# A change to a kernel

A Trainium2 kernel in raw Bass. Each change is traced through the code before it is run; then its result is given, and at the end why.

## The inputs

The reference program's inputs, by name, type and shape:

~~~text
x: float32 [3125, 128]
src: int32 [100000]
dst: int32 [100000]
edge_type_8: int32 [100000]
L0_gnn_W1: float32 [128, 128]
L0_gnn_b1: float32 [128]
L0_gnn_g1: float32 [128]
L0_gnn_beta1: float32 [128]
L0_gnn_W2: float32 [128, 128]
L0_gnn_b2: float32 [128]
L0_gnn_g2: float32 [128]
L0_gnn_beta2: float32 [128]
L0_gnn_W3: float32 [128, 128]
L0_gnn_b3: float32 [128]
L0_gnn_g3: float32 [128]
L0_gnn_beta3: float32 [128]
L1_gnn_W: float32 [128, 128]
L1_gnn_b: float32 [128]
L2_gnn_eps: float32 [1]
L2_gnn_W1: float32 [128, 128]
L2_gnn_b1: float32 [128]
L2_gnn_g1: float32 [128]
L2_gnn_beta1: float32 [128]
L2_gnn_W2: float32 [128, 128]
L2_gnn_b2: float32 [128]
L2_gnn_g2: float32 [128]
L2_gnn_beta2: float32 [128]
L3_gnn_W1: float32 [8, 128, 256]
L3_gnn_root1: float32 [128, 256]
L3_gnn_b1: float32 [256]
L3_gnn_W2: float32 [8, 256, 128]
L3_gnn_root2: float32 [256, 128]
L3_gnn_b2: float32 [128]
~~~

## The kernel

This version passes the check below. Parts that the changes do not touch are left out, as marked.

~~~python
from contextlib import ExitStack
import concourse.bass as bass
from concourse import mybir
ALU = mybir.AluOpType
ACT = mybir.ActivationFunctionType
AX = mybir.AxisListType
F32 = mybir.dt.float32
F16 = mybir.dt.float16
I32 = mybir.dt.int32
U32 = mybir.dt.uint32
P = 128
EPS = 1e-5
REL = 8
WA, WA_LOG2 = 16, 4
WR, WR_LOG2 = 64, 6
REGS = 32
# ... lines 17 to 23 stand in the diff
class Mark:
    def __init__(self, sem):
        self.sem, self.n = sem, 0
    def up(self, by=1):
        self.n += by
        return self.n
# ... lines 30 to 47 left out
def gnn_stack(nc, io, out):
    N, D = io["x"].shape
    E = io["src"].shape[0]
    NB = -(-N // P)
    NP = NB * P
    FULL = N // P
    TAILN = N - FULL * P
    T = -(-E // P)
    TB = -(-T // P)
    TFULL = (E // P) // P
    TROWS = E // P - TFULL * P
    TREST = E - (E // P) * P
    TLAST = T - TFULL * P
# ... lines 61 to 66 stand in the diff
    NCH = -(-NP // CH)
    chunk = [(c * CH, min(CH, NP - c * CH)) for c in range(NCH)]
    quads = [range(b, min(b + 4, NB)) for b in range(0, NB, 4)]
    NQ = len(quads)
    G = WR * REL // P
    GN = P // REL
    NW4 = NB * P // WR
    WPB = P // WR
    RR = REL + 1
    GB = WPB * G
    ctx = ExitStack()
    with ctx:
        def sem(name):
            return ctx.enter_context(nc.semaphore(name))
        def sb(name, shape, dt, where=None):
            return (where or ctx).enter_context(nc.sbuf_tensor(name, shape, dt))
# ... lines 83 to 88 stand in the diff
        ones_row = sb("ones_row", [1, P], F32)
        xres = sb("xres", [P, NB, D], F32)
        zT = sb("zT", [P, NP], F32)
        znode = zT[:, :].rearrange("p (b d) -> p b d", d=D)
        stats = sb("stats", [P, NB, 6], F32)
        mv = sb("mv", [P, NB, 2], F32)
        rstd = sb("rstd", [P, NB], F32)
        root = sb("root", [P, 2, NB], F32)
        nmr = sb("nmr", [P, NB], F32)
# ... lines 98 to 103 stand in the diff
        scr_c = nc.dram_tensor("scr_code", [P, JR], F32, kind="Internal").ap()
        table1 = nc.dram_tensor("table1", [NP, 2 * D], F16, kind="Internal").ap()
        table2 = nc.dram_tensor("table2", [NP * REL, 2 * D], F16, kind="Internal").ap()
# ... lines 107 to 115 left out
        def carve(shape, dt=F32):
            n = 1
            for k in shape[1:]:
                n *= k
            v = flat[0:shape[0], carved[0]:carved[0] + n]
            carved[0] += n
            shape = list(shape)
            if dt == F16:
                shape[-1] *= 2
            if dt != F32:
                v = v.bitcast(dt)
            if len(shape) == 3:
                v = v.rearrange("p (a b) -> p a b", b=shape[2])
            if len(shape) == 4:
                v = v.rearrange("p (a b c) -> p a b c", b=shape[2], c=shape[3])
            assert carved[0] <= NB * NP // 2
            return v
# ... lines 133 to 142 left out
        steps = carve([P, JA])
        steps16 = carve([P, JA // 2 + 1], F16)
        ends = carve([P, 4, TB])
        span = carve([P, 4, TB])
        tcol = carve([P, TB])
        tmp_i = carve([P, TB], I32)
        v_i = carve([P, 2, TB, P], I32)
        S_LO, S_HI, TYPE, D_LO, D_HI, TILE = 0, 1, 2, (3, 5), (4, 6), 7
        piece = carve([P, 8, TB, P // 2], F16)
        NPICK = 5
        pick = carve([P, 2 * NPICK, CH // 2], F16)
        exp_f = carve([P, 6, CH])
# ... lines 155 to 166 stand in the diff
        NC = NB * WA
        NG_LO = -(-JA // LG)
        own = ExitStack()
        iota = sb("iota", [P, NC], F16, own)
        minus_iota = sb("minus_iota", [P, P], F16, own)
        lo_hot = sb("lo_hot", [P, NLO, LG, P], F16, own)
        hi_hot = sb("hi_hot", [P, NHI, NC], F16, own)
        own.close()
        dense = ExitStack()
        split = sb("split", [P, NB, 2, D], F16, dense)
        hT = split[:, :, :, :].rearrange("p b s d -> p (b s d)").bitcast(F32)
        weights = sb("weights", [P, 7, D], F32, dense)
        deg = sb("deg", [P, NB], F32, dense)
        dinv = sb("dinv", [P, NB], F32, dense)
        W_NAMES = ["L0_gnn_W1", "L0_gnn_W2", "L0_gnn_W3", "L1_gnn_W", "L2_gnn_W1", "L2_gnn_W2"]
        WT = {name: weights[:, k, :] for k, name in enumerate(W_NAMES)}
# ... lines 183 to 198 stand in the diff
        w1_r = w1.rearrange("p (r o) -> p r o", o=H)
        w2_r = w2.rearrange("p (h r d) -> p h r d", r=RR, d=D)
        ones_all = carve([P, P])
        parts = carve([P, 2, REL * 2, D // 2], F16)
        w1p = sb("w1p", [P, 2, RR, H], F16, rel)
# ... lines 204 to 209 stand in the diff
        scales = sb("scales", [P, 2, 4], F32, rel)
        unscale = sb("unscale", [P, 8], F32, rel)
# ... lines 212 to 217 stand in the diff
        root_out = znode
        PRODUCTS = ((1, 0), (0, 1), (0, 0))
        W2C = REL * D
        assert W2C == 2 * CH
        x_in, param_in, prev_in, plan_out, weight_in = (
            sem(n) for n in ("x_in", "param_in", "prev_in", "plan_out", "weight_in"))
        tab_in = [sem(f"tab_in{i}") for i in range(3)]
        list_in, l3_in, table1_out, final_out = (sem(n) for n in ("list_in", "l3_in", "table1_out", "final_out"))
        table2_out = [sem(f"table2_out{i}") for i in range(2)]
        gathered = [sem(f"gathered{i}") for i in range(NG)]
        PARAMS = 16 * (len(ROW_NAMES) + len(COL_NAMES) + HB + 1)
        const_set, cleared, own_dve, own_act, own_pool = (
            sem(n) for n in ("const_set", "cleared", "own_dve", "own_act", "own_pool"))
        ends_set, picked_abs, picked_hot, picked, sums_read, rows_set, planned = (
            sem(n) for n in ("ends_set", "picked_abs", "picked_hot", "picked", "sums_read", "rows_set", "planned"))
        iotas_set, till_set, till_sum, ends_row, words_set, weight_set, gates_set, gate, pad_zero = (
            sem(n) for n in ("iotas_set", "till_set", "till_sum", "ends_row", "words_set", "weight_set", "gates_set", "gate",
                             "pad_zero"))
        low_pool, low_dve, high, crossed, evicted, window_free, selfed = (
            sem(n) for n in ("low_pool", "low_dve", "high", "crossed", "evicted", "window_free", "selfed"))
        turned = [sem(f"turned{t}") for t in range(2)]
        back_act = [sem(f"back_act{t}") for t in range(2)]
        back_dve = [sem(f"back_dve{t}") for t in range(2)]
        counted = [sem(f"counted{t}") for t in range(2)]
        degree_read = [sem(f"degree_read{t}") for t in range(2)]
        var_set, root_set, x_top, x_max = (sem(n) for n in ("var_set", "root_set", "x_top", "x_max"))
        pre_split, split_hi, split_lo, summed, z_act, projected, proj_read, normed, norm_act, norm_dve = (
            sem(n) for n in ("pre_split", "split_hi", "split_lo", "summed", "z_act", "projected", "proj_read",
                             "normed", "norm_act", "norm_dve"))
        w_turned, w_set, eps_set = (sem(n) for n in ("w_turned", "w_set", "eps_set"))
# ... lines 248 to 256 stand in the diff
            sem(n) for n in ("hid_sum", "hid_relu", "hid_high", "hid_low", "tab_sum", "root_sum", "tab_high", "tab_low",
# ... lines 258 to 263 stand in the diff
        NREL = len(PICKS) - NADJ
        SUMS_OF = ({0: [S_LO], 1: [S_HI], 2: [D_LO[0], D_HI[0]], 3: [TILE]},
# ... lines 266 to 308 left out
        def _(e):
# ... lines 310 to 328 left out
            least = e.alloc_register("least_free")
# ... lines 330 to 342 left out
            e.dma_start(index[:, :, :], scr_i).then_inc(list_in, 16)
            e.dma_start(code_r[:, :], scr_c).then_inc(list_in, 16)
            e.dma_start(win[:, :], scr_w).then_inc(list_in, 16)
            e.dma_start(w1_r[:, 0:REL, :], io["L3_gnn_W1"].rearrange("r k o -> k r o")).then_inc(l3_in, 16)
            e.dma_start(w1_r[:, REL, :], io["L3_gnn_root1"]).then_inc(l3_in, 16)
            for h in range(HB):
                e.dma_start(w2_r[:, h, 0:REL, :],
                            io["L3_gnn_W2"][:, h * P:h * P + P, :].rearrange("r k o -> k r o")).then_inc(l3_in, 16)
            e.dma_start(w2_r[:, :, REL, :], io["L3_gnn_root2"].rearrange("(h k) o -> k h o", k=P)).then_inc(l3_in, 16)
            for i, quad in enumerate(quads):
                q0, q1 = quad[0], quad[-1] + 1
# ... lines 354 to 364 stand in the diff
                n_act += sum(final_by_act(b) for b in quad)
                n_dve += sum(not final_by_act(b) for b in quad)
# ... lines 367 to 371 left out
                else:
                    if q0 < FULL:
                        e.dma_start(out[q0 * P:FULL * P, :].rearrange("(b p) d -> p b d", p=P),
                                    xres[:, q0:FULL, :]).then_inc(final_out, 16)
                    e.dma_start(out[FULL * P:N, :], xres[0:TAILN, FULL, :]).then_inc(final_out, 16)
# ... lines 377 to 388 stand in the diff
                    rws = P if b < TFULL else TLAST
                    np_ = c * TB + b
# ... lines 391 to 394 left out
                    for i, kinds in SUMS_OF[k].items():
                        for q in kinds:
                            m = e.matmul(bank[4 * side + i][:, 0:n], piece[0:rws, q, b, :], pick[0:rws, 2 * s + 1, 0:n],
# ... lines 398 to 400 left out
            words = [e.alloc_register(f"banks_of{i}") for i in range(WORDS)]
            e.wait_ge(words_set, 1)
            for j in range(JA):
# ... lines 404 to 413 left out
                word = e.snap(words[w % WORDS], min_val=0, max_val=NWIN ** FIELDS - 1)
# ... lines 415 to 499 left out
            e.transpose(bank[7][:, 0:P], WT["L1_gnn_W"], ident[:, :]).then_inc(w_turned, 1)
# ... lines 501 to 509 left out
            for b in range(NB):
                m = e.transpose(bank[b // 4 % 7][:, b % 4 * P:b % 4 * P + P], cur[:, b * P:b * P + P], ident[:, :])
                if b % 4 == 3 or b == NB - 1:
# ... lines 513 to 530 stand in the diff
            starts = [0, RR, 14, 16, 24]
            bits = {starts[i] + p: (i, p) for i, (_, _, pieces) in enumerate(SQUARES) for p in range(len(pieces))}
            def between(t):
                if t in bits:
                    i, p = bits[t]
                    _, to, pieces = SQUARES[i]
                    if t == 0:
                        e.wait_ge(squared, 4)
                        e.wait_ge(ones_set, 1)
                    if p == 0 and i >= 2:
                        e.wait_ge(bound_set, {2: 2, 3: 1, 4: 3}[i])
                    v = pieces[p]
                    e.matmul(to[:, 0:v.shape[1]], ones_all[:, :], v, start=(p == 0), stop=(p == len(pieces) - 1),
                             skip_group_check=True).then_inc(square_sum, 1)
# ... lines 545 to 588 left out
            e.wait_ge(w_low, RR + HB * RR)
# ... lines 590 to 597 left out
                table_rows(nb)
            e.wait_ge(tab_low, 2 * NB)
# ... lines 600 to 606 stand in the diff
                    e.wait_ge(stats_read, before + 1)
                e.matmul(to, ident[:, :], root_out[:, nb, :], start=True, stop=False, skip_group_check=True)
                for w in range(nb * WPB, (nb + 1) * WPB):
# ... lines 610 to 612 left out
                    for g in slots:
                        m = e.matmul(to, place[:, w % WPB * G, :], sums[:, w, g, 0:D], start=False,
                                     stop=(w % WPB == WPB - 1 and g == 3), skip_group_check=True)
                m.then_inc(placed, 1)
        @block.gpsimd
        def _(e):
            e.memset(ident[:, :], 0.0).then_inc(const_set, 1)
# ... lines 620 to 646 left out
            e.partition_all_reduce(small[:, 7:8], small[:, 6:7], P, bass.bass_isa.ReduceOp.max).then_inc(x_max, 1)
            e.wait_ge(summed, NCH * 5)
# ... lines 649 to 663 stand in the diff
                    s = j % NG
                    if base + j >= NG:
                        e.wait_ge(scattered, base + j - NG + 1 if j >= NG else base)
                    e.indirect_dma_start(
                        gath[:, s, 0:2 * D], None, table,
                        bass.IndirectOffsetOnAxis(ap=index[:, which, j:j + 1].bitcast(U32), axis=0)).then_inc(gathered[s], 16)
            e.wait_ge(list_in, 48)
# ... lines 671 to 679 stand in the diff
            e.wait_ge(inv_set, 2)
            for w in range(NW4):
                e.tensor_scalar(sums[:, w, 2, 0:D], sums[:, w, 2, 0:D], inv[:, w * G + 2:w * G + 3], None,
                                ALU.mult).then_inc(scaled_pool, 1)
        @block.scalar
        def _(e):
            for k, name in enumerate(ROW_NAMES):
                e.dma_start(rows[:, k, :],
                            io[name].rearrange("(a d) -> a d", a=1).broadcast_to([P, D])).then_inc(param_in, 16)
# ... lines 689 to 703 left out
            for c, (k, a0, n) in enumerate(PICKS):
                for b in range(TB):
# ... lines 706 to 708 left out
                    e.activation(pick[:, 2 * (np_ % NPICK), 0:n], steps16[:, a0:a0 + n], ACT.Abs,
                                 bias=span[:, 2 * k, b:b + 1], scale=1.0).then_inc(picked_abs, 1)
            for i in range(NWIN):
# ... lines 712 to 714 left out
                if b == 4:
                    e.wait_ge(sums_read, len(PICKS))
# ... lines 717 to 723 stand in the diff
                k = w % REGS
                if k == 0:
                    n = min(REGS, NWA - w)
                    e.load(end_regs[0:n], end_row[:, w:w + n])
                e.reg_alu(least, end_regs[k], 1, ALU.max)
                e.wait_ge(crossed, least)
                v = bank[(w + 1) % NWIN][:, 0:NC]
                e.activation(adj[:, :, w * WA:(w + 1) * WA], v.rearrange("p (h n) -> p h n", n=WA), ACT.Copy).then_inc(evicted, 1)
                if w < NWA - NWIN:
                    e.wait_ge(evicted, w + 1)
                    e.activation(v, v, ACT.Copy, scale=0.0).then_inc(window_free, 1)
# ... lines 735 to 761 left out
            def normalize(dst, src, quad):
                for b in quad:
                    if b % 2:
                        e.activation(dst[:, b, :], src[:, b, :], ACT.Identity, bias=nmr[:, b:b + 1],
                                     scale=rstd[:, b:b + 1]).then_inc(norm_act, 1)
# ... lines 767 to 821 left out
            for layer in (1, 2):
                for c, (c0, n) in enumerate(chunk):
                    e.wait_ge(mlp_sum, NCH * (layer - 1) + c + 1)
                    e.activation(nxt[:, c0:c0 + n], bank[c][:, 0:n], ACT.Identity, bias=COL[f"L2_gnn_b{layer}"],
                                 scale=1.0).then_inc(mlp_out, 1)
# ... lines 827 to 830 left out
                e.activation(nxt[:, 0:half], nxt[:, 0:half], ACT.Relu, bias=small[:, 8:9],
                             scale=small[:, 6:7]).then_inc(mlp_relu, 1)
                e.activation(nxt[:, half:NP], nxt[:, half:NP], ACT.Relu, bias=small[:, 8:9],
                             scale=small[:, 6:7]).then_inc(mlp_relu, 1)
# ... lines 835 to 837 left out
            for quad in quads:
                normalize(xres, xres, quad)
                dves += sum(b % 2 == 0 for b in quad)
# ... lines 841 to 846 stand in the diff
            e.activation(sqb, colp[:, 8:8 + HB], ACT.Square).then_inc(squared, 1)
# ... lines 848 to 860 stand in the diff
                for h in range(2):
                    v = bank[h][:, :].rearrange("p (r n) -> p r n", n=WR)
                    hi = rowT[:, s, 0, 0:REL, h * WR:(h + 1) * WR]
                    e.wait_ge(row_turned, 2 * nb + h + 1)
                    if h == 0 and nb >= 2:
                        e.wait_ge(hid_sum, nb - 1)
                    e.activation(hi, v, ACT.Copy).then_inc(row_high, 1)
                e.wait_ge(x_turned, nb + 1)
                e.activation(rowT[:, s, 0, REL, :], bank[2][:, 0:P], ACT.Copy, scale=FX).then_inc(x_high, 1)
            def hidden(nb):
# ... lines 871 to 874 left out
                for o in range(HB):
                    e.activation(h32[:, o, :], bank[3][:, o * P:o * P + P], ACT.Relu, bias=unscale[:, 4 + o:5 + o],
                                 scale=unscale[:, 0:1]).then_inc(hid_relu, 1)
# ... lines 878 to 881 left out
            def table_rows(nb):
                s = nb % 2
                for y in range(2):
# ... lines 885 to 888 left out
                    e.activation(rows2[:, :, 0, :], bank[4 + y].rearrange("p (r d) -> p r d", d=D), ACT.Identity,
                                 scale=unscale[:, 2:3]).then_inc(tab_high, 1)
# ... lines 891 to 893 left out
            for nb in range(NB):
                if nb + 1 < NB:
                    hidden(nb + 1)
# ... lines 897 to 902 stand in the diff
                    e.activation(sums[:, w, g, 0:D], sums[:, w, g, 0:D], ACT.Identity,
                                 scale=inv[:, w * G + g:w * G + g + 1]).then_inc(scaled_act, 1)
            def final_rows(b0, b1):
                for b in range(b0, b1):
                    if final_by_act(b):
                        e.activation(xres[:, b, :], final_place(b)[1], ACT.Identity,
                                     bias=nmr[:, b:b + 1], scale=rstd[:, b:b + 1]).then_inc(norm_act, 1)
# ... lines 910 to 916 left out
        def _(e):
# ... lines 918 to 945 left out
            for k, lg, W in ((0, WA_LOG2, WA), (1, WR_LOG2, WR)):
# ... lines 947 to 956 left out
                e.scalar_tensor_tensor(out=v_i[:, 0, :, :], in0=tile3, scalar=float(W), in1=tab_i[:, 1, :, :],
                                       op0=ALU.mult, op1=ALU.add).then_inc(own_dve, 1)
# ... lines 959 to 961 left out
            e.memset(ends[0:1, 1:4:2, 0:1], -1.0).then_inc(own_dve, 1)
            a = own.up()
            e.wait_ge(own_dve, a)
            e.tensor_tensor(span[:, 0:4:2, :], ends[:, 0:4:2, :], ends[:, 1:4:2, :], ALU.add).then_inc(own_dve, 1)
            e.wait_ge(own_dve, own.up())
            e.tensor_scalar(span[:, 0:4:2, :], span[:, 0:4:2, :], -0.5, -0.5, ALU.mult, ALU.add).then_inc(own_dve, 1)
            own.up()
            e.tensor_tensor(span[:, 1:4:2, :], ends[:, 0:4:2, :], ends[:, 1:4:2, :], ALU.subtract).then_inc(own_dve, 1)
            e.wait_ge(own_dve, own.up())
# ... lines 971 to 982 stand in the diff
                W = (WA, WR)[k]
                sets = bank[4 * (c % 2):4 * (c % 2) + 4]
                st = steps[:, a0:a0 + n]
                PLACE, GE, IN, WIN, X, Y = (exp_f[:, i, 0:n] for i in range(6))
                e.wait_ge(picked, TB * (c + 1))
                e.wait_ge(own_dve, own.n)
                e.scalar_tensor_tensor(out=PLACE, in0=st, scalar=-float(W), in1=sets[2][:, 0:n], op0=ALU.mult,
                                       op1=ALU.add).then_inc(own_dve, 1)
                at_place = own.up()
                e.scalar_tensor_tensor(out=WIN, in0=sets[3][:, 0:n], scalar=-1.0, in1=st, op0=ALU.mult,
                                       op1=ALU.add).then_inc(own_dve, 1)
# ... lines 994 to 1091 left out
            e.wait_ge(evicted, NWA)
            e.wait_ge(pad_zero, 1)
# ... lines 1094 to 1100 stand in the diff
                for k, p in enumerate(TURNS[t]):
                    i, j0, n = p["i"], p["j0"], p["n"]
                    if "dve" in (p["a"], p["b"]):
                        e.wait_ge(turned[t], k + 1)
                    if p["a"] == "dve":
                        e.tensor_copy(adj[:, j0:j0 + n, i * P:i * P + P],
                                      flip(bank[p["pa"]].bitcast(F16), n)).then_inc(back_dve[t], 1)
                    if p["b"] == "dve":
                        e.tensor_copy(adj[:, i, j0 * P:(j0 + n) * P],
                                      bank[p["pb"]].bitcast(F16)[:, 0:n * P]).then_inc(back_dve[t], 1)
# ... lines 1111 to 1231 left out
            for layer in (1, 2, 3):
                bias = ROW[f"L0_gnn_b{layer}"]
                scale = small[:, 2 * layer:2 * layer + 1]
# ... lines 1235 to 1301 left out
            for layer in (1, 2):
# ... lines 1303 to 1312 left out
                e.wait_ge(own_dve, own.up())
                e.tensor_tensor(small[:, 7:8], mv[:, 0, 0:1], small[:, 6:7], ALU.mult).then_inc(own_dve, 1)
# ... lines 1315 to 1320 stand in the diff
                e.tensor_tensor(xres[:, b0:b0 + n, :], xres[:, b0:b0 + n, :],
                                bank[i % 7][:, 0:n * P].rearrange("p (b d) -> p b d", d=P), ALU.add).then_inc(own_dve, 1)
# ... lines 1323 to 1327 left out
            for quad in quads:
                normalize(xres, xres, quad)
                e.wait_ge(norm_act, normal_acts.n)
# ... lines 1331 to 1362 stand in the diff
                e.wait_ge(own_dve, own.up())
                e.tensor_scalar(inv[:, :], inv[:, :], factor, None, ALU.mult).then_inc(inv_set, 1)
                e.wait_ge(inv_set, which + 1)
            SUMMED = {}
            total = 0
# ... lines 1368 to 1373 stand in the diff
                    e.tensor_reduce(bound[:, 8:9], bank[6][:, 0:H], AX.X, ALU.add).then_inc(bound_set, 1)
                elif t == 12:
                    e.wait_ge(square_sum, SUMMED["B1"])
                    e.tensor_reduce(bound[:, 1:2], bank[7][:, 0:HB], AX.X, ALU.add).then_inc(bound_set, 1)
                elif t == 13:
                    e.wait_ge(bound_set, 2)
                    e.scalar_tensor_tensor(out=bound[:, 2:3], in0=bound[:, 8:9], scalar=float(RR * D), in1=bound[:, 1:2],
                                           op0=ALU.mult, op1=ALU.add).then_inc(own_dve, 1)
                    own.up()
                elif t in (18, 20):
                    q = (t - 18) // 2
                    e.wait_ge(square_sum, SUMMED[f"w2{q}"])
                    e.tensor_reduce(bound[:, 3 + q:4 + q], bank[7 - q][:, :], AX.X, ALU.max).then_inc(own_dve, 1)
# ... lines 1387 to 1390 left out
                elif t == 26:
                    e.wait_ge(square_sum, SUMMED["R2"])
                    e.tensor_reduce(bound[:, 7:8], bank[7][:, 0:HB * D], AX.X, ALU.add).then_inc(bound_set, 1)
                elif t == 27:
                    e.wait_ge(bound_set, 5)
                    e.tensor_reduce(bound[:, 10:11], bound[:, 5:8], AX.X, ALU.add).then_inc(own_dve, 1)
                    own.up()
                elif t == 28:
                    e.wait_ge(own_dve, own.n)
                    e.tensor_reduce(bound[:, 0:1], bound[:, 3:5], AX.X, ALU.max).then_inc(own_dve, 1)
                    own.up()
                elif t == 29:
                    e.wait_ge(own_dve, own.n)
                    e.tensor_scalar(bound[:, 9:10], bound[:, 2:3], 2.0, None, ALU.mult).then_inc(own_dve, 1)
                    own.up()
# ... lines 1406 to 1413 stand in the diff
                elif t == 33:
                    e.wait_ge(own_dve, own.n)
                    e.tensor_scalar(boundi[:, :], bound[:, 12:16].bitcast(I32), 0x7F800000, None,
                                    ALU.bitwise_and).then_inc(own_dve, 1)
                    own.up()
                elif t == 34:
                    e.wait_ge(own_dve, own.n)
                    e.tensor_scalar(scales[:, 1, :], boundi[:, :].bitcast(F32), 2.0 ** -14, None,
                                    ALU.mult).then_inc(own_dve, 1)
                    own.up()
                elif t == 35:
                    e.wait_ge(own_dve, own.n)
                    e.reciprocal(scales[:, 0, :], scales[:, 1, :]).then_inc(scale_set, 1)
                elif t == 36:
                    e.wait_ge(scale_set, 1)
                    e.scalar_tensor_tensor(out=unscale[:, 0:1], in0=scales[:, 0, 1:2], scalar=1.0 / FX,
                                           in1=scales[:, 1, 0:1], op0=ALU.mult, op1=ALU.mult).then_inc(own_dve, 1)
                    own.up()
                elif t == 37:
                    e.tensor_tensor(unscale[:, 1:2], scales[:, 1, 1:2], scales[:, 1, 2:3], ALU.mult).then_inc(own_dve, 1)
                    own.up()
                elif t == 38:
                    e.wait_ge(own_dve, own.n)
                    e.tensor_tensor(unscale[:, 2:3], unscale[:, 1:2], scales[:, 0, 3:4], ALU.mult).then_inc(own_dve, 1)
                    own.up()
                elif t == 39:
# ... lines 1440 to 1457 stand in the diff
                                inv[:, g0:g0 + GB].unsqueeze(2).broadcast_to([P, GB, D]), ALU.mult).then_inc(row_scaled, 1)
            e.wait_ge(sums_zero, 1)
            e.wait_ge(list_in, 48)
            e.wait_ge(rel_set, 2)
            relation_sums(0, 1.0)
            def turn_rows(nb):
                s = nb % 2
                for h in range(2):
# ... lines 1466 to 1468 left out
                    e.tensor_tensor(lo, v, hi, ALU.subtract).then_inc(row_low, 1)
# ... lines 1470 to 1476 left out
            def table_rows(nb):
# ... lines 1478 to 1485 left out
                e.scalar_tensor_tensor(out=root_out[:, nb, :], in0=bank[6][:, 0:P], scalar=unscale[:, 1:2],
                                       in1=ROW["L3_gnn_b2"], op0=ALU.mult, op1=ALU.add).then_inc(root_read, 1)
# ... lines 1488 to 1492 left out
            for nb in range(NB):
# ... lines 1494 to 1497 left out
                if nb + 3 < NB:
                    scale_rows(nb + 3)
# ... lines 1500 to 1506 stand in the diff
                    if g == 1:
                        e.wait_ge(scaled_act, slots_of(w)[3])
                    else:
                        e.wait_ge(scaled_pool, w + 1)
                    e.scalar_tensor_tensor(out=sums[:, w, g, 0:D], in0=sums[:, w, g, 0:D],
                                           scalar=inv[:, w * G + g:w * G + g + 1], in1=sums[:, w, g - 1, 0:D],
                                           op0=ALU.mult, op1=ALU.add).then_inc(slots_added, 1)
# ... lines 1514 to 1536 left out
def kernel(**inputs):
# ... lines 1538 to 1543 left out
    for name in _INS:
        a = _np.ascontiguousarray(inputs[name])
        arrays[f"in_{name}_dram"] = a
        io[name] = nc.dram_tensor(f"in_{name}_dram", a.shape, _mybir.dt.from_np(a.dtype), kind="ExternalInput").ap()
# ... lines 1548 to 1552 left out
~~~

## The check

Each version is built for the chip and then run in the instruction-level simulator with its race detector on. The run must end, and the outputs must be finite and agree with the reference within bounds. A version can fail by a data race, a semaphore race, a deadlock, NaN or inf, wrong values, a read of memory that it has not written, or a refusal by the build. The simulator fills memory that was never written with NaN and refuses most reads of bytes that still belong to an earlier tile. The race detector takes semaphore waits and drains, with what follows from them, as order. Queue order serves between TensorE's matmuls and transposes, except in the row-tile case below; on another engine it does not order a compute instruction's write after an earlier compute instruction's read, whatever the distance. It also counts as data races, when nothing orders them, two engines on one PSUM bank and 32-partition quadrant, reads included; two matmuls from different row tiles of one tiling mode into one bank and quadrant; and two Pool instructions in which different Q7 cores both read or both write the same 16 partitions, the cores being counted from each operand's start partition. A wait on an engine's compute instruction covers its earlier compute instructions. Most reads of SBUF or PSUM bytes last written under another tensor's name are refused, padding included.

## Change 1, to the kernel above

~~~diff
--- before.py
+++ after.py
@@ -17,7 +17,7 @@
 POOL_SHARE = (2, 5)
 WORDS = 8
 FIELDS = 8
-AHEAD = 4
+REL_FIELDS = 16
 FX = 1024.0
 ROWS_FIRST = 8
 EARLY = 3
@@ -61,6 +61,10 @@
     NWA = -(-N // WA)
     JA = T + NWA - 1
     JR = T + -(-N // WR) - 1
+    NPAIR = 2
+    GATE = 2
+    RWORD = -(-JR // REL_FIELDS)
+    RGATE = -(-JR // GATE)
     H = io["L3_gnn_W1"].shape[2]
     HB = H // P
     CH = 512
@@ -83,6 +87,7 @@
         banks = ctx.enter_context(nc.psum_tensor("banks", [P, 8, CH], F32))
         bank = [banks[:, i, :] for i in range(8)]
         pair = [banks[:, 2 * i:2 * i + 2, :].rearrange("p a b -> p (a b)") for i in range(4)]
+        pairs = banks[:, :, :].rearrange("p (a b) c -> p a (b c)", b=2)
         ident = sb("ident", [P, P], F32)
         ident16 = sb("ident16", [P, P], F16)
         ones16 = sb("ones16", [P, 1], F16)
@@ -98,6 +103,8 @@
         small = sb("small", [P, 16], F32)
         smalli = sb("smalli", [P, 2], I32)
         rows = sb("rows", [P, 12, D], F32)
+        NWR = -(-N // WR)
+        rel_end_row = sb("rel_end_row", [1, NWR], I32)
         colp = sb("colp", [P, 16], F32)
         scr_w = nc.dram_tensor("scr_windows", [1, JR], I32, kind="Internal").ap()
         scr_i = nc.dram_tensor("scr_index", [P, 2, JR], I32, kind="Internal").ap()
@@ -155,12 +162,11 @@
         out_i = carve([P, 2, CH], I32)
         out_c = carve([P, CH])
         wrow_i = carve([1, CH], I32)
-        till = carve([P, TB, NWA // 2], F16)
+        till = carve([P, TB, (NWA + NWR + 1) // 2], F16)
         win_pad = carve([P, NWORD, FIELDS])
         turn_i = carve([P, NWORD, FIELDS], I32)
         weight = carve([P, FIELDS])
         word_f = carve([P, NWORD])
-        assert NWA % 2 == 0
         LG = 4
         NLO, NHI, NWIN = 8, 8, 8
         AHEAD_LO, AHEAD_HI = 5, 6
@@ -183,16 +189,16 @@
         dense.close()
         rel = ExitStack()
         carved[0] = 0
-        NG = 6
-        NPAIR = 3
+        NG, NH = 8, 8
         sums = carve([P, NW4, G, D + 1])
         gath = carve([P, NG, D + 1], F16)
-        hot = carve([P, NG, G * P // 2], F16)
+        hot = carve([P, NH, G * P // 2], F16)
         iota_r = carve([P, G * P // 2], F16)
         index = carve([P, 2, JR], I32)
         code_r = carve([P, JR])
         win = carve([1, JR], I32)
-        place = carve([P, REL, P])
+        rel_gate_row = carve([1, RGATE], I32)
+        rel_word_row = carve([1, RWORD], I32)
         inv = carve([P, NW4 * G])
         w1 = carve([P, RR * H])
         w2 = carve([P, HB * RR * D])
@@ -204,6 +210,7 @@
         w2p = w1.bitcast(F16).rearrange("p (q h r d) -> p q h r d", q=2, h=HB, r=RR)
         rowT = w2.bitcast(F16).rearrange("p (s q r n) -> p s q r n", s=2, q=2, r=RR)
         hTp = sb("hTp", [P, 2, 2, HB, P], F16, rel)
+        place = sb("place", [P, REL, P], F32, rel)
         h32 = sb("h32", [P, HB, P], F32, rel)
         bound = sb("bound", [P, 16], F32, rel)
         boundi = sb("boundi", [P, 4], I32, rel)
@@ -212,6 +219,14 @@
         rel.close()
         adj_ctx.close()
         sums_g = sums[:, :, :, :].rearrange("p w g d -> p (w g) d")
+        sums_0 = sums_g.rearrange("p k d -> p (k d)")
+        NPAD = RWORD * REL_FIELDS
+        bit_i = sums_0[0:1, 0:NPAD].bitcast(I32)
+        bit_f = sums_0[0:1, NPAD:2 * NPAD].rearrange("p (a b) -> p a b", b=REL_FIELDS)
+        bit_sum = sums_0[0:1, 2 * NPAD:2 * NPAD + RWORD]
+        bit_weight = sums_0[0:1, 2 * NPAD + RWORD:2 * NPAD + RWORD + REL_FIELDS]
+        zero = sums[:, NW4 - 1, :, :]
+        assert NWR < NW4 and 2 * NPAD + RWORD + REL_FIELDS <= NWR * G * (D + 1)
         sq1, sqr = zT[:, 0:RR * H], zT[:, RR * H:RR * H + HB * D]
         sq2 = w1p.rearrange("p q r o -> p (q r o)").bitcast(F32)[:, 0:HB * REL * D]
         sqb = h32[:, 0, 0:HB]
@@ -248,9 +263,11 @@
         mlp_sum, mlp_out, mlp_scale, mlp_relu, mlp_turned, x_added = (
             sem(n) for n in ("mlp_sum", "mlp_out", "mlp_scale", "mlp_relu", "mlp_turned", "x_added"))
         rel_set, place_set, ones_set, sums_zero = (sem(n) for n in ("rel_set", "place_set", "ones_set", "sums_zero"))
-        hot_set, scattered, accumulated = (sem(n) for n in ("hot_set", "scattered", "accumulated"))
-        squared, square_sum, bound_set, bound_root, scale_set, w_high, w_low = (
-            sem(n) for n in ("squared", "square_sum", "bound_set", "bound_root", "scale_set", "w_high", "w_low"))
+        hot_set, scattered, emptied, bits_ready, rel_words_set, rel_gates_set, rel_gate = (
+            sem(n) for n in ("hot_set", "scattered", "emptied", "bits_ready", "rel_words_set", "rel_gates_set", "rel_gate"))
+        pair_free = [sem(f"pair_free{p}") for p in range(2)]
+        squared, square_sum, bound_set, scale_set, w_high, w_low = (
+            sem(n) for n in ("squared", "square_sum", "bound_set", "scale_set", "w_high", "w_low"))
         row_scaled, row_turned, row_high, row_low, x_turned, x_high, x_low = (
             sem(n) for n in ("row_scaled", "row_turned", "row_high", "row_low", "x_turned", "x_high", "x_low"))
         hid_sum, hid_relu, hid_high, hid_low, tab_sum, root_sum, tab_high, tab_low, root_read, root_ready = (
@@ -258,6 +275,8 @@
                              "root_read", "root_ready"))
         inv_set, scaled_act, scaled_pool, slots_added, placed, stats_read = (
             sem(n) for n in ("inv_set", "scaled_act", "scaled_pool", "slots_added", "placed", "stats_read"))
+        def pair_sums(c):
+            return pair[c].rearrange("p (g d) -> p g d", g=G)[:, :, 0:D + 1]
         PICKS = [(0, a0, min(CH, JA - a0)) for a0 in range(0, JA, CH)]
         NADJ = len(PICKS)
         PICKS += [(1, a0, min(CH, JR - a0)) for a0 in range(0, JR, CH)]
@@ -354,11 +373,23 @@
                 e.wait_ge(split_lo, NQ * 5 + i + 1)
                 e.dma_start(table1[q0 * P:q1 * P, :].rearrange("(b p) f -> p b f", p=P),
                             split[:, q0:q1, :, :].rearrange("p b q d -> p b (q d)")).then_inc(table1_out, 16)
+            rel_regs = [e.alloc_register(f"rel_gate{i}") for i in range(WORDS)]
+            def open_gates(which):
+                for g in range(RGATE):
+                    if g % WORDS == 0:
+                        n = min(WORDS, RGATE - g)
+                        e.load(rel_regs[0:n], rel_gate_row[:, g:g + n])
+                    e.reg_alu(least, rel_regs[g % WORDS], 1, ALU.max)
+                    e.wait_ge(pair_free[which], least)
+                    e.sem_inc(rel_gate, 1)
+            e.wait_ge(rel_gates_set, 1)
+            open_gates(0)
             for nb in range(NB):
                 s = nb % 2
                 e.wait_ge(tab_low, 2 * nb + 2)
                 e.dma_start(table2[nb * P * REL:(nb + 1) * P * REL, :].rearrange("(p r) f -> p (r f)", r=REL),
                             parts[:, s, :, :].rearrange("p r d -> p (r d)")).then_inc(table2_out[s], 16)
+            open_gates(1)
             n_dve, n_act = 0, 0
             for i, quad in enumerate(quads):
                 q0, q1 = quad[0], quad[-1] + 1
@@ -377,12 +408,13 @@
             e.wait_ge(final_out, 16 * (NQ + (quads[-1][0] < FULL)))
         @block.tensor
         def _(e):
-            e.wait_ge(till_set, TB)
+            e.wait_ge(till_set, 2 * TB)
             for b in range(TB):
                 rws = P if b < TFULL else TLAST
-                m = e.matmul(bank[0][0:1, 0:NWA], ones16[0:rws, :], till[0:rws, b, :], start=(b == 0), stop=(b == TB - 1))
+                m = e.matmul(bank[0][0:1, 0:NWA + NWR], ones16[0:rws, :], till[0:rws, b, 0:NWA + NWR], start=(b == 0),
+                             stop=(b == TB - 1))
             m.then_inc(till_sum, 1)
-            e.wait_ge(ends_row, 1)
+            e.wait_ge(ends_row, 2)
             for c, (k, a0, n) in enumerate(PICKS):
                 side = c % 2
                 for b in range(TB):
@@ -513,18 +545,24 @@
                     m.then_inc(mlp_turned, 1)
             def scatter(which):
                 base = which * JR
+                e.wait_ge(rel_words_set, 1)
                 for j in range(JR):
-                    s = j % NG
+                    s, w = j % NG, j // REL_FIELDS
+                    if j % (REL_FIELDS * WORDS) == 0:
+                        n = min(WORDS, RWORD - w)
+                        e.load(words[0:n], rel_word_row[:, w:w + n])
+                    if j % GATE == 0:
+                        e.wait_ge(rel_gate, which * RGATE + j // GATE + 1)
                     uses = which * (-(-(JR - s) // NG)) + j // NG + 1
                     e.wait_ge(gathered[s], 16 * uses)
                     e.wait_ge(hot_set, base + j + 1)
-                    if j >= NPAIR:
-                        e.wait_ge(accumulated, base + j - NPAIR + 1)
-                    ps = pair[j % NPAIR]
+                    word = e.snap(words[w % WORDS], min_val=0, max_val=2 ** REL_FIELDS - 1)
+                    c = e.snap(word // 2 ** (j % REL_FIELDS) % NPAIR, min_val=0, max_val=NPAIR - 1)
+                    ps = pairs[:, bass.ds(c, 1), :].rearrange("p o n -> p (o n)")
                     for g in range(G):
                         for q, (a, b) in enumerate([(D, 2 * D + 1), (0, D)]):
-                            m = e.matmul(ps[:, g * CH // 2:g * CH // 2 + b - a], hot[:, s, g * P:g * P + P],
-                                         gath[:, s, a:b], start=(q == 0), stop=(q == 1), skip_group_check=True)
+                            m = e.matmul(ps[:, g * CH // 2:g * CH // 2 + b - a], hot[:, j % NH, g * P:g * P + P],
+                                         gath[:, s, a:b], start=False, stop=True, skip_group_check=True)
                     m.then_inc(scattered, 1)
                     if which == 0 and j >= REGS:
                         between(j - REGS)
@@ -600,7 +638,7 @@
             scatter(1)
             e.wait_ge(place_set, WPB * P // WR)
             e.wait_ge(root_ready, 1)
-            e.wait_ge(accumulated, 2 * JR)
+            e.wait_ge(emptied, 2 * NWR)
             for nb in range(NB):
                 before, to = final_place(nb)
                 if before is not None:
@@ -649,15 +687,11 @@
             e.memset(gath[:, :, :], 1.0).then_inc(rel_set, 1)
             e.iota(iota_r[:, :], pattern=[[1, G * P]], base=0, channel_multiplier=0,
                    allow_small_or_imprecise_dtypes=True).then_inc(rel_set, 1)
-            e.memset(place[:, :, :], 0.0).then_inc(own_pool, 1)
-            e.wait_ge(own_pool, 1)
-            for a in range(0, P, WR):
-                for w in range(WPB):
-                    e.tensor_copy(place[a:a + WR, w * G:(w + 1) * G, w * WR:(w + 1) * WR],
-                                  ident[a:a + WR, a:a + WR].unsqueeze(1).broadcast_to([WR, G, WR])).then_inc(place_set, 1)
-                    e.wait_ge(place_set, a // WR * WPB + w + 1)
             e.memset(ones_all[:, :], 1.0).then_inc(ones_set, 1)
-            e.memset(sums[:, :, :, :], 0.0).then_inc(sums_zero, 1)
+            e.memset(zero, 0.0).then_inc(sums_zero, 1)
+            e.memset(bit_i[:, JR:NPAD], 0).then_inc(bits_ready, 1)
+            for k in range(REL_FIELDS):
+                e.memset(bit_weight[:, k:k + 1], float(2 ** k)).then_inc(bits_ready, 1)
             def gather(which, table):
                 base = which * JR
                 for j in range(JR):
@@ -671,9 +705,14 @@
             e.wait_ge(rel_set, 2)
             e.wait_ge(table1_out, 16 * NQ)
             gather(0, table1)
-            for nb in range(NB):
-                e.wait_ge(row_turned, 2 * nb + 2)
-                e.memset(sums_g[:, nb * GB:(nb + 1) * GB, :], 0.0).then_inc(sums_zero, 1)
+            e.wait_ge(scattered, JR)
+            e.memset(place[:, :, :], 0.0).then_inc(own_pool, 1)
+            e.wait_ge(own_pool, 1)
+            for a in range(0, P, WR):
+                for w in range(WPB):
+                    e.tensor_copy(place[a:a + WR, w * G:(w + 1) * G, w * WR:(w + 1) * WR],
+                                  ident[a:a + WR, a:a + WR].unsqueeze(1).broadcast_to([WR, G, WR])).then_inc(place_set, 1)
+                    e.wait_ge(place_set, a // WR * WPB + w + 1)
             for s in range(2):
                 e.wait_ge(table2_out[s], 16 * ((NB - s + 1) // 2))
             gather(1, table2)
@@ -717,7 +756,7 @@
                 e.activation(bank[b][:, 0:NC], steps16[:, 0:NC], ACT.Copy, scale=0.0).then_inc(window_free, 1)
             e.wait_ge(planned, NADJ)
             e.wait_ge(plan_out, 48 * NREL)
-            e.wait_ge(ends_row, 1)
+            e.wait_ge(ends_row, 2)
             end_regs = [e.alloc_register(f"window_end{i}") for i in range(REGS)]
             least = e.alloc_register("least_crossed")
             for w in range(NWA):
@@ -841,6 +880,24 @@
                 e.wait_ge(norm_dve, dves)
                 e.wait_ge(norm_act, normals.n)
                 split_high(xres, quad, FX)
+            def clear_pairs(which):
+                for c in range(NPAIR):
+                    e.activation(pair_sums(c), zero, ACT.Copy).then_inc(pair_free[which], 1)
+            def empty_pairs(which):
+                for w in range(NWR):
+                    k = w % WORDS
+                    if k == 0:
+                        n = min(WORDS, NWR - w)
+                        e.load(end_regs[0:n], rel_end_row[:, w:w + n])
+                    e.reg_alu(least, end_regs[k], 1, ALU.max)
+                    if which:
+                        e.reg_alu(least, least, which * JR, ALU.add)
+                    e.wait_ge(scattered, least)
+                    e.activation(sums[:, w, :, :], pair_sums(w % NPAIR), ACT.Copy).then_inc(emptied, 1)
+                    e.wait_ge(emptied, which * NWR + w + 1)
+                    e.activation(pair_sums(w % NPAIR), zero, ACT.Copy).then_inc(pair_free[which], 1)
+            e.wait_ge(sums_zero, 1)
+            clear_pairs(0)
             e.wait_ge(l3_in, 16 * (3 + HB))
             e.wait_ge(table1_out, 16 * NQ)
             e.activation(sq1[:, :], w1[:, :], ACT.Square).then_inc(squared, 1)
@@ -848,13 +905,8 @@
             e.activation(sqr.rearrange("p (h d) -> p h d", d=D), w2_r[:, :, REL, :], ACT.Square).then_inc(squared, 1)
             e.activation(sq2.rearrange("p (h c) -> p h c", h=HB), w2_r[:, :, 0:REL, :].rearrange("p h r d -> p h (r d)"),
                          ACT.Square).then_inc(squared, 1)
-            e.wait_ge(bound_set, 6)
-            e.activation(bound[:, 12:16], bound[:, 8:12], ACT.Sqrt).then_inc(bound_root, 1)
-            e.wait_ge(scale_set, 1)
-            e.activation(w1p[:, 0, :, :].rearrange("p r o -> p (r o)"), w1[:, :], ACT.Identity,
-                         scale=scales[:, 0, 0:1]).then_inc(w_high, 1)
-            e.wait_ge(w_low, RR)
-            e.activation(w2p[:, 0, :, :, :], w2_r[:, :, :, :], ACT.Identity, scale=scales[:, 0, 2:3]).then_inc(w_high, 1)
+            e.wait_ge(rel_words_set, 1)
+            empty_pairs(0)
             e.wait_ge(w_low, RR + HB * RR)
             def turn_rows(nb):
                 s = nb % 2
@@ -897,6 +949,10 @@
                 if nb + 2 < NB:
                     turn_rows(nb + 2)
                 table_rows(nb)
+            e.wait_ge(row_low, 2 * NB)
+            e.wait_ge(x_low, NB)
+            clear_pairs(1)
+            empty_pairs(1)
             e.wait_ge(inv_set, 2)
             for w in range(NW4):
                 for g in slots_of(w)[0]:
@@ -971,12 +1027,19 @@
             e.tensor_scalar(span[:, 1:4:2, :], span[:, 1:4:2, :], 0.5, None, ALU.mult).then_inc(ends_set, 1)
             e.tensor_tensor(ends[:, 1, :], ends[:, 0, :], tcol[:, :], ALU.subtract).then_inc(own_dve, 1)
             e.wait_ge(own_dve, own.up())
+            e.tensor_tensor(ends[:, 3, :], ends[:, 2, :], tcol[:, :], ALU.subtract).then_inc(own_dve, 1)
             for b in range(TB):
-                e.tensor_scalar(till[:, b, :], steps16[:, 0:NWA], ends[:, 1, b:b + 1], None, ALU.is_ge).then_inc(till_set, 1)
+                e.tensor_scalar(till[:, b, 0:NWA], steps16[:, 0:NWA], ends[:, 1, b:b + 1], None, ALU.is_ge).then_inc(till_set, 1)
+            e.wait_ge(own_dve, own.up())
+            for b in range(TB):
+                e.tensor_scalar(till[:, b, NWA:NWA + NWR], steps16[:, 0:NWR], ends[:, 3, b:b + 1], None,
+                                ALU.is_ge).then_inc(till_set, 1)
             e.memset(win_pad[:, :, :], 0.0).then_inc(own_dve, 1)
             own.up()
             e.wait_ge(till_sum, 1)
             e.scalar_tensor_tensor(out=end_row, in0=bank[0][0:1, 0:NWA], scalar=1.0, in1=steps[0:1, 0:NWA],
+                                   op0=ALU.add, op1=ALU.add).then_inc(ends_row, 1)
+            e.scalar_tensor_tensor(out=rel_end_row[:, :], in0=bank[0][0:1, NWA:NWA + NWR], scalar=1.0, in1=steps[0:1, 0:NWR],
                                    op0=ALU.add, op1=ALU.add).then_inc(ends_row, 1)
             def expand(c):
                 k, a0, n = PICKS[c]
@@ -1094,7 +1157,6 @@
             for b in range(NB):
                 a = e.tensor_tensor(adj[:, b, b * P:b * P + P], adj[:, b, b * P:b * P + P], ident16[:, :], ALU.add)
             a.then_inc(selfed, 1)
-            regs = [e.alloc_register(f"window{i}") for i in range(REGS)]
             variances, highs, lows = Mark(var_set), Mark(split_hi), Mark(split_lo)
             projections, normals, normal_acts, norms = Mark(projected), Mark(norm_dve), Mark(norm_act), Mark(normed)
             def turn(t):
@@ -1315,6 +1377,22 @@
                 e.wait_ge(own_dve, own.up())
                 e.tensor_tensor(small[:, 8:9], COL[f"L2_gnn_beta{layer}"], small[:, 7:8], ALU.subtract).then_inc(mlp_scale, 1)
                 cur, nxt = nxt, cur
+            e.wait_ge(list_in, 48)
+            e.wait_ge(bits_ready, 1 + REL_FIELDS)
+            e.tensor_scalar(bit_i[:, 0:JR], win[:, :], NPAIR - 1, None, ALU.bitwise_and).then_inc(own_dve, 1)
+            own.up()
+            e.tensor_scalar(rel_gate_row[:, 0:JR // GATE], win[:, GATE - 1:JR:GATE], 1, None, ALU.add).then_inc(own_dve, 1)
+            own.up()
+            if JR % GATE:
+                e.tensor_scalar(rel_gate_row[:, JR // GATE:RGATE], win[:, JR - 1:JR], 1, None, ALU.add).then_inc(own_dve, 1)
+                own.up()
+            e.wait_ge(own_dve, own.n)
+            e.tensor_tensor(bit_f, bit_i.rearrange("p (a b) -> p a b", b=REL_FIELDS),
+                            bit_weight.unsqueeze(1).broadcast_to([1, RWORD, REL_FIELDS]), ALU.mult).then_inc(rel_gates_set, 1)
+            e.wait_ge(rel_gates_set, 1)
+            e.tensor_reduce(bit_sum, bit_f, AX.X, ALU.add).then_inc(own_dve, 1)
+            e.wait_ge(own_dve, own.up())
+            e.tensor_copy(rel_word_row[:, :], bit_sum).then_inc(rel_words_set, 1)
             for i, quad in enumerate(quads):
                 b0, n = quad[0], len(quad)
                 e.wait_ge(mlp_turned, i + 1)
@@ -1331,32 +1409,17 @@
                 e.wait_ge(norm_dve, normals.n)
                 split_low(xres, quad, FX)
             def one_hot(which, j):
-                s, base = j % NG, which * JR
-                if base + j >= NG:
-                    e.wait_ge(scattered, base + j - NG + 1 if j >= NG else base)
+                s, base = j % NH, which * JR
+                if base + j >= NH:
+                    e.wait_ge(scattered, base + j - NH + 1 if j >= NH else base)
                 e.tensor_scalar(hot[:, s, :], iota_r[:, :], code_r[:, j:j + 1], None, ALU.is_equal).then_inc(hot_set, 1)
             def relation_sums(which, factor):
-                base = which * JR
-                for j in range(AHEAD):
+                for j in range(JR):
                     one_hot(which, j)
-                for j in range(JR):
-                    ps = pair[j % NPAIR]
-                    if j % REGS == 0:
-                        n = min(REGS, JR - j)
-                        e.load(regs[0:n], win[0:1, j:j + n])
-                    e.wait_ge(scattered, base + j + 1)
-                    if j:
-                        e.wait_ge(accumulated, base + j)
-                    c = e.snap(regs[j % REGS], min_val=0, max_val=NW4 - 1)
-                    a = sums[:, bass.ds(c, 1), :, :].rearrange("p o g d -> p (o g) d")
-                    e.tensor_tensor(a, a, ps[:, :].rearrange("p (g d) -> p g d", g=G)[:, :, 0:D + 1],
-                                    ALU.add).then_inc(accumulated, 1)
-                    if j + AHEAD < JR:
-                        one_hot(which, j + AHEAD)
                     if which == 0 and j >= REGS:
                         between(j - REGS)
                 cnt = sums[:, :, :, D].rearrange("p w g -> p (w g)")
-                e.wait_ge(accumulated, base + JR)
+                e.wait_ge(emptied, (which + 1) * NWR)
                 e.tensor_scalar(inv[:, :], cnt, 1.0, None, ALU.max).then_inc(own_dve, 1)
                 e.wait_ge(own_dve, own.up())
                 e.reciprocal(inv[:, :], inv[:, :]).then_inc(own_dve, 1)
@@ -1368,6 +1431,7 @@
             for name, _, pieces in SQUARES:
                 total += len(pieces)
                 SUMMED[name] = total
+            SECOND = 41 + 2 * RR
             def between(t):
                 if t == 10:
                     e.wait_ge(square_sum, SUMMED["W1"])
@@ -1406,8 +1470,16 @@
                 elif t == 30:
                     e.wait_ge(own_dve, own.n)
                     e.tensor_tensor(bound[:, 11:12], bound[:, 9:10], bound[:, 0:1], ALU.mult).then_inc(bound_set, 1)
+                elif t == 31:
+                    e.wait_ge(bound_set, 6)
+                    e.tensor_scalar(bound[:, 12:16].bitcast(I32), bound[:, 8:12].bitcast(I32), 1, 0x7FC00000,
+                                    ALU.logical_shift_right, ALU.bitwise_and).then_inc(own_dve, 1)
+                    e.wait_ge(own_dve, own.up())
+                    e.tensor_scalar(bound[:, 12:16].bitcast(I32), bound[:, 12:16].bitcast(I32), 0x1FC00000, None,
+                                    ALU.add).then_inc(own_dve, 1)
+                    own.up()
                 elif t == 32:
-                    e.wait_ge(bound_root, 1)
+                    e.wait_ge(own_dve, own.n)
                     e.tensor_scalar(bound[:, 12:16], bound[:, 12:16], 2.0 ** -50, 2.0 ** 60, ALU.max,
                                     ALU.min).then_inc(own_dve, 1)
                     own.up()
@@ -1440,18 +1512,24 @@
                     e.tensor_scalar(unscale[:, 4:4 + HB], colp[:, 8:8 + HB], scales[:, 0, 1:2], None,
                                     ALU.mult).then_inc(own_dve, 1)
                     own.up()
-                elif 41 <= t < 41 + RR:
-                    r = t - 41
-                    if r == 0:
-                        e.wait_ge(w_high, 1)
-                    e.scalar_tensor_tensor(out=w1p[:, 1, r, :], in0=w1_r[:, r, :], scalar=scales[:, 0, 0:1],
-                                           in1=w1p[:, 0, r, :], op0=ALU.mult, op1=ALU.subtract).then_inc(w_low, 1)
-                elif 42 + RR <= t < 42 + RR + HB * RR:
-                    h, r = divmod(t - 42 - RR, RR)
-                    if h == 0 and r == 0:
-                        e.wait_ge(w_high, 2)
-                    e.scalar_tensor_tensor(out=w2p[:, 1, h, r, :], in0=w2_r[:, h, r, :], scalar=scales[:, 0, 2:3],
-                                           in1=w2p[:, 0, h, r, :], op0=ALU.mult, op1=ALU.subtract).then_inc(w_low, 1)
+                elif 41 <= t < 41 + 2 * RR:
+                    r = (t - 41) // 2
+                    if t % 2:
+                        e.tensor_scalar(w1p[:, 0, r, :], w1_r[:, r, :], scales[:, 0, 0:1], None, ALU.mult).then_inc(w_high, 1)
+                    else:
+                        e.wait_ge(w_high, r + 1)
+                        e.scalar_tensor_tensor(out=w1p[:, 1, r, :], in0=w1_r[:, r, :], scalar=scales[:, 0, 0:1],
+                                               in1=w1p[:, 0, r, :], op0=ALU.mult, op1=ALU.subtract).then_inc(w_low, 1)
+                elif SECOND <= t < SECOND + 2 * HB * RR:
+                    k = (t - SECOND) // 2
+                    h, r = divmod(k, RR)
+                    if (t - SECOND) % 2 == 0:
+                        e.tensor_scalar(w2p[:, 0, h, r, :], w2_r[:, h, r, :], scales[:, 0, 2:3], None,
+                                        ALU.mult).then_inc(w_high, 1)
+                    else:
+                        e.wait_ge(w_high, RR + k + 1)
+                        e.scalar_tensor_tensor(out=w2p[:, 1, h, r, :], in0=w2_r[:, h, r, :], scalar=scales[:, 0, 2:3],
+                                               in1=w2p[:, 0, h, r, :], op0=ALU.mult, op1=ALU.subtract).then_inc(w_low, 1)
             def scale_rows(nb):
                 g0 = nb * GB
                 e.tensor_tensor(sums_g[:, g0:g0 + GB, 0:D], sums_g[:, g0:g0 + GB, 0:D],
@@ -1500,7 +1578,6 @@
                 table_rows(nb)
             e.wait_ge(root_read, NB)
             e.tensor_tensor(root_out, root_out, xres[:, :, :], ALU.add).then_inc(root_ready, 1)
-            e.wait_ge(sums_zero, 1 + NB)
             relation_sums(1, scales[:, 1, 3:4])
             def add_slots(w):
                 for g in slots_of(w)[1]:
~~~

### Trace

1. Hunks in order.
- Constants: AHEAD is replaced by REL_FIELDS=16; NPAIR goes from 3 to 2; GATE=2, RWORD and RGATE are new.
- `pairs` is a four-pair view of PSUM; `rel_end_row` is a new SBUF tensor.
- `till` widens to NWA+NWR columns, and the NWA parity assert goes.
- gath and hot get 8 slots; `place` moves out of the carve into `rel`; gate and word rows are carved.
- Bit scratch and `zero` are views of `sums`.
- Semaphores: accumulated and bound_root go; emptied, bits_ready, rel_words_set, rel_gates_set, rel_gate and pair_free[2] come.
- SP runs open_gates twice. PE sums the wider till, and its scatter writes a register-chosen pair with `start=False`.
- Pool clears only `zero` and the padding of `bit_i`, sets the bit weights, and fills place later.
- ACT gets clear_pairs and empty_pairs and loses the weight splits.
- DVE gets the second till, the bit words, a bit-pattern square root and the weight splits, and loses the accumulate loop.

2. `till`, ends and `rel_end_row`. `ends[:, 3, :]` is overwritten; is its old value still needed? The subtraction into `span[:, 1:4:2, :]` read it and was waited on by `e.wait_ge(own_dve, own.up())`. The new subtract increments own_dve, and a second `own.up()` wait precedes the relation till loop. PE waits for till_set 2*TB and reads `0:NWA + NWR`, all written. DVE writes end_row and rel_end_row, two ends_row increments, and both PE and ACT now wait for 2. Closed.

3. Window sequence. JR = T + NWR - 1 is a staircase in which each j advances either tile or window by one, so a gate's two j values differ by at most one window. `win[:, GATE - 1:JR:GATE]` yields JR//2 entries, and an odd JR gets its own last entry. Each entry is window+1. Is pair_free large enough at that value? clear_pairs gives 2, which covers windows 0 and 1. Window w needs w-2 emptied and cleared: 2 + (w-2) + 1 = w+1. The count agrees. A gate whose second j opens window w+1 needs w-1 emptied, and w-1's last j lies before the gate, so no cycle arises.

4. Bit words. Pool writes `bit_i[:, JR:NPAD]` and 16 weights, 17 increments, and DVE waits for `1 + REL_FIELDS`. DVE writes `bit_i[:, 0:JR]`, waits on own_dve, multiplies, waits for rel_gates_set, reduces, waits, copies to int32. Sums stay below 65536, exact in fp32. The scratch lies in windows below NWR, and ACT writes those windows only after `e.wait_ge(rel_words_set, 1)`; the DVE reads of the scratch come no later than that copy. `zero` is window NW4-1, outside the scratch by the assert. Pool writes it before sums_zero, for which ACT waits. Ordered.

5. Accumulation without `first_mm`. The Trainium skill's PSUM page says ScalarE writes leave has_written alone and that zero is the only seed safe either way. Each pair is seeded with 0 over `[P, G, D+1]`, exactly the 129 columns the matmuls name at stride 256. If a bit is set the matmul adds to 0, if clear it overwrites, and the next one adds. The values come out right.

6. `place` and `h32` in `rel` now lie over bytes that `dense` used for split and weights. Pool writes place after `e.wait_ge(scattered, JR)`. Scattered follows gathered, which follows table1_out, so the split reads are over, and the weights were used long before. `h32` is written by ACT after its own table1_out wait. Nothing open.

7. DVE arithmetic. At t=31 shift and AND are both bitwise. The integer add of 0x1FC00000 works on multiples of 2^22 below 2^31, exact in fp32. For t from 59, w2p writes over w1: the first goes over w1_r's first row, whose readers at t=41 and 42 are covered by the later w_high wait at t=44. From t=60 each odd-step wait covers all w1 reads. The one-hot look-ahead of 8 keeps DVE ahead of PE, so the square_sum and bound_set waits can be met.

8. First trips of empty_pairs(0). w=0: ACT waits scattered >= rel_end_row[0], copies pair 0 to sums[:,0], increments emptied, waits emptied >= 1, writes zero to pair 0, increments pair_free[0] to 3. w=1 uses pair 1 and brings it to 4. A middle trip is the same, and PE's reuse of the pair passes through pair_free, SP and rel_gate.

9. Last trip, w = NWR-1. The copy raises emptied to NWR. Then ACT still issues `e.activation(pair_sums(w % NPAIR), zero, ACT.Copy).then_inc(pair_free[which], 1)`, bringing pair_free[0] to NWR+2. Who waits for that value? SP's largest wait is the last window + 1 = NWR. That is reached at the clear of w = NWR-3. The clear of NWR-2 precedes the last emptied copy and is covered by a wait on emptied NWR. The clear of NWR-1 is covered by no pair_free wait, and every line naming this new semaphore stands in the diff.

10. Who touches those banks next? DVE waits `e.wait_ge(emptied, (which + 1) * NWR)`, which covers the last copy but not the clear after it. It makes inv, raises inv_set, and scale_rows raises row_scaled. PE then transposes rows into bank[0] and bank[1]: ACT's turn_rows reads `v = bank[h][:, :]` after `row_turned`. It also writes x into bank[2] and the hidden sum into bank[3]. Whichever parity NWR has, the last clear falls on banks 0-1 or 2-3, both rewritten by PE.

11. Could an older semaphore close it? PE's row-turning code is left out. After the clear, ACT's next step is `e.wait_ge(w_low, RR + HB * RR)`, and then turn_rows, whose row_high follows row_turned. For an odd NWR, no ACT increment other than pair_free can fall between the clear and PE's first transpose without a cycle. For an even NWR the bank is 2, and x_high needs x_turned first, though row_high could come before it and cover the clear if PE waited on it.
Which parity holds? `NWR < NW4` needs a tail of at most 64 nodes, so NW4 = 2*NB gives NWR = 2*NB - 1, odd. The last pair is therefore 0, banks 0 and 1, and PE's transposes into them have no order with the ACT write.

12. Remaining places. clear_pairs(1) follows `row_low` and `x_low`, which cover the reads of banks 0-2; bank 3's hid_relu waits stand in lines left out. At the end of empty_pairs(1) PE waits only for `emptied` 2*NWR before its ident matmul into final_place, whose banks are left out; the same gap may recur there. The build shows no refusal and the `rel` growth is small.

13. Weighing. Gates, counts, seeds and scratch close. The last window's clear in empty_pairs(0) is a PSUM write by ACT on banks 0-1 that nothing orders before PE's row transposes into the same banks. DVE's three inv steps make an overlap in time unlikely, but the detector judges by waits, so the forecast is a data race reported there.

Verdict before the run: it fails with a data race (chance of passing: 12 in 100).

### Result

The version failed with a data race.

~~~text
PsumBankConflict: PSUM bank conflict (core 0): PE WRITE(banks) and the earlier Activation WRITE(banks) both use PSUM bank 0, partitions 0-31, and nothing orders them: the earlier instruction is Activation instruction #815 and engine PE is only synchronized with Activation instructions through #814.
Prior Instruction I-100315 : ACT Activation wait:S[emptied]>=49 out=[dt.float32@banks_set:[[4096, 128], [256, 4], [1, 129]]] in=[dt.float32@adj_set+25284:[[40000, 128], [1, 516]], 0, 1, 0] func=ActivationFunctionType.Copy  update:S[pair_free0]++1
Current Instruction I-55248 :  PE Matmult wait:S[row_scaled]>=1 out=[dt.float32@banks_set:[[4096, 128], [1, 128]]] in=[dt.float32@ident_set:[[128, 128], [1, 128]], dt.float32@adj_set:[[40000, 128], [1, 128]]] start_tensor_calc=True stop_tensor_calc=True is_transpose=True tile_size=(128, 128) tile_position=(0, 0) 
~~~

## Trying a fix

Steps 9 to 11 found this: `emptied>=49` makes NWR 49, so #815 is window 48's clear, behind its copy #814. DVE's `emptied` wait reaches #814 only. Dropping the last NPAIR clears cures both passes, including their late reads of `zero`, since no gate needs them.

~~~diff
--- before.py
+++ after.py
@@ -896,5 +896,6 @@
                     e.activation(sums[:, w, :, :], pair_sums(w % NPAIR), ACT.Copy).then_inc(emptied, 1)
                     e.wait_ge(emptied, which * NWR + w + 1)
-                    e.activation(pair_sums(w % NPAIR), zero, ACT.Copy).then_inc(pair_free[which], 1)
+                    if w < NWR - NPAIR:
+                        e.activation(pair_sums(w % NPAIR), zero, ACT.Copy).then_inc(pair_free[which], 1)
             e.wait_ge(sums_zero, 1)
             clear_pairs(0)
~~~

Each pass now gives 2 initial increments plus NWR - 2 clears, so `pair_free` still reaches NWR, the largest gate value. The clear of window NWR - 3 precedes the last copy, so the wait on `emptied` covers every clear and its read of `zero`. No memory is added. The remaining risk is a hidden second fault, chiefly bank 3 before `clear_pairs(1)` or the final placement, where lines are left out; the printed orders make that unlikely. Chance of passing: 84 in 100.

The patched version passed the check.

The run confirms the guard in the simulator; the patched version was not run on a chip. It cures the fault by removing two clears per pass whose zeros nothing used, and gives up no overlap and no part of the change. For those last two trips the `emptied` wait stays without a clear behind it, which is harmless. No run tested the second pass's share alone, so a race there is not proven.

## Why change 1 failed

The deciding rule is the check's bank rule, which the Trainium skill's PSUM page also states: two engines on one bank and quadrant need an order, writes against writes included. A wait on a compute instruction covers the earlier compute instructions of its engine, not one issued later.

Before the change no engine refilled the pairs: PE's first matmul of each group had `start=(q == 0)`, and DVE's last read was covered by its wait on `accumulated` before `row_scaled`.

On a chip an overlap would collide, or a late clear would zero transposed rows. DVE's several instructions in between make an overlap unlikely; not run.

The trace in hindsight. The trace's forecast was right, by the real cause. Steps 9 to 11 decided it, and their NWR = 2*NB - 1 agrees with the message's 49 for NB 25.

Step 12 has false words. Step 12, "PE waits only for `emptied` 2*NWR": the printed lines also wait for place_set and root_ready. Neither is raised by ACT after that clear, so its doubt stands. The patched version drops the last two clears in both passes, since the guard serves both.

Recounted and holding: 17 bit increments, w+1 gates, NWR+2 = 51, first w2p step t = 59.

The result settles parity and the lack of cover in PE's left-out row-turning lines. Steps 6 and 12 rested partly on left-out lines.

To carry over. When a loop ends each trip by refilling a PSUM buffer for a later trip, check the last trips: find an order that covers the final refill before another engine next reads or writes those banks, or leave the refill out where no later trip uses it, and compare the semaphore's final count with the largest value waited for.
